# A change to a kernel

A Trainium2 kernel in raw Bass. Each change is traced through the code before it is run; then its result is given, and at the end why.

## The inputs

From the reference program:

~~~python
kernel_name = 'mk_prb_d2_jaxref_r8_58c9eb'
~~~

The reference program's inputs, by name, type and shape:

~~~text
L0_attn_hidden_states: float32 [2, 1024, 128]
L0_attn_q_w: float32 [768, 128]
L0_attn_k_w: float32 [768, 128]
L0_attn_v_w: float32 [192, 128]
L0_attn_a_w: float32 [6, 128]
L0_attn_b_w: float32 [6, 128]
L0_attn_g_w: float32 [192, 128]
L0_attn_o_w: float32 [128, 192]
L0_attn_conv_q_w: float32 [768, 4]
L0_attn_conv_k_w: float32 [768, 4]
L0_attn_conv_v_w: float32 [192, 4]
L0_attn_A_log: float32 [6]
L0_attn_dt_bias: float32 [6]
L0_attn_norm_weight: float32 [192]
L0_ffn_Wqkv: float32 [6, 128, 3072]
L0_ffn_q_scale: float32 [6, 64]
L0_ffn_k_scale: float32 [6, 64]
L0_ffn_Wo: float32 [6, 1024, 128]
L0_ffn_ln_g: float32 [6, 128]
L0_ffn_ln_b: float32 [6, 128]
L0_ffn_W1: float32 [6, 128, 682]
L0_ffn_b1: float32 [6, 682]
L0_ffn_W2: float32 [6, 341, 128]
L0_ffn_b2: float32 [6, 128]
L1_attn_Wq: float32 [128, 128]
L1_attn_bq: float32 [128]
L1_attn_Wk: float32 [128, 128]
L1_attn_bk: float32 [128]
L1_attn_Wv: float32 [128, 128]
L1_attn_bv: float32 [128]
L1_attn_Wo: float32 [128, 128]
L1_attn_bo: float32 [128]
L1_ffn_col_emb: float32 [16, 128]
L1_ffn_gate_w1: float32 [128, 64]
L1_ffn_gate_b1: float32 [64]
L1_ffn_gate_w2: float32 [64, 16]
L1_ffn_gate_b2: float32 [16]
L1_ffn_W_cols: float32 [16, 128, 32]
L1_ffn_b_cols: float32 [16, 32]
L1_ffn_proj_w: float32 [512, 128]
L1_ffn_proj_b: float32 [128]
L1_ffn_ln_g: float32 [128]
L1_ffn_ln_b: float32 [128]
~~~

## The kernel

This version passes the check below. Parts that the changes do not touch are left out, as marked.

~~~python
# ... lines 1 to 4 stand in the diff
F32 = mybir.dt.float32
BF16 = mybir.dt.bfloat16
I32 = mybir.dt.int32
ALU = mybir.AluOpType
ACT = mybir.ActivationFunctionType
AX = mybir.AxisListType.X
P = 128
BATCH, SEQ, D = 2, 1024, 128
NT = BATCH * SEQ // P
TB = SEQ // P
NEG = -1e30
EXP_MAX = 87.0
def buffers(nc, ctx):
    taken = []
    def sb(name, shape, dt=F32):
        return ctx.enter_context(nc.sbuf_tensor(name, shape, dt))
    def ps(name, shape, dt=F32):
        return ctx.enter_context(nc.psum_tensor(name, shape, dt))
    def sem(name):
        taken.append(nc.alloc_semaphore(name))
        return taken[-1]
    def clear():
        if taken:
            nc.clear_and_free_semaphores(taken)
            nc.all_engine_barrier()
    ctx.callback(clear)
    return sb, ps, sem
RSQRT_STEPS = 15
def rsqrt(eng, y, x, tmp, low, shift, done, n, tick):
    def step(ins, k):
        ins.then_inc(done, 1)
        eng.wait_ge(done, n + k)
        eng.sem_inc(tick, 1)
    step(eng.tensor_scalar(x, x, shift, low, ALU.add, ALU.max), 1)
    step(eng.tensor_scalar(y.bitcast(I32), x.bitcast(I32), -0.5, float(0x5F3759DF), ALU.mult, ALU.add), 2)
    step(eng.tensor_scalar(x, x, -0.5, None, ALU.mult), 3)
    for i in range(3):
        step(eng.tensor_tensor(tmp, y, y, ALU.mult), 4 * i + 4)
        step(eng.tensor_tensor(tmp, tmp, x, ALU.mult), 4 * i + 5)
        step(eng.tensor_scalar(tmp, tmp, 1.5, None, ALU.add), 4 * i + 6)
        last = eng.tensor_tensor(y, tmp, y, ALU.mult)
# ... lines 46 to 52 stand in the diff
        st = sb(tag + "_st", [P, NT, 6])
        mv = sb(tag + "_mv", [P, NT, 2])
# ... lines 55 to 63 stand in the diff
                dve.bn_stats(st[:, t, :], x[:, t, :]).then_inc(st_rdy, 1)
            dve.wait_ge(st_rdy, NT)
# ... lines 66 to 88 stand in the diff
                    mm = pe.transpose(tp[g % 2][:, k, :], xn[:, GT * g + k, :], ident[:])
                mm.then_inc(tp_done, 1)
        @block.scalar
        def _(act):
            for g in range(NT // GT):
# ... lines 94 to 100 stand in the diff
        vT = sb("vT", [P, len(VB), BATCH * SEQ])
        gate = sb("gate", [P, NT, VD])
        beta = sb("beta", [P, NT, GH])
        logdecay = sb("logdecay", [P, NT, GH])
        decay = sb("decay", [P, 3, NT, GH])
        rinv = sb("rinv", [P, 2 * GH, NT])
# ... lines 107 to 120 stand in the diff
KD, VD = GH * HK, GH * HV
VB = [(0, 128), (128, VD - 128)]
NBLK = 2 * GH + len(VB)
LEVELS = 7
FIRST, LAST = 4, LEVELS - 1
BLK = 1 << FIRST
PROBS = GH * P // BLK
# ... lines 128 to 143 stand in the diff
        zab = sb("d_zab", [P, NT, 2 * GH])
        za = sb("d_za", [P, NT, GH])
# ... lines 146 to 151 left out
        unit = sb("d_unit", [P, 4 * GH - 1])
        proj = [ps(f"d_proj{i}", [P, SEQ]) for i in range(2)]
# ... lines 154 to 160 stand in the diff
        raw_rdy = sem("d_raw_rdy")
        conv_rdy = sem("d_conv_rdy")
# ... lines 163 to 176 left out
        tick = {e: sem(f"d_tick_{e}") for e in ("pe", "act", "dve", "pool")}
        def rows(f):
            return P if f < 2 * GH else VB[f - 2 * GH][1]
        def convolved(f, b):
            if f < GH:
                return qT[:, f, bass.ds(b * SEQ, SEQ)]
            if f < 2 * GH:
# ... lines 184 to 195 stand in the diff
            pe.wait_ge(init, 1)
            with pe.Fori(0, BATCH) as b:
                for f in range(NBLK):
                    i = b * NBLK + f
                    m = rows(f)
                    pe.wait_ge(conv_rdy, i + 1)
                    pe.sem_inc(tick["pe"], 1)
# ... lines 203 to 207 left out
                    if f >= 2:
# ... lines 209 to 213 left out
                        for c in range(SEQ // 512):
                            mm = pe.matmul(norms[c][0:2 * GH, :], unit[:, 2 * GH - 1 - head:4 * GH - 1 - head],
                                           sqd[f % 2][:, 512 * c:512 * c + 512], start=(head == 0), stop=(head == 2 * GH - 1),
                                           skip_group_check=True)
# ... lines 218 to 335 left out
        def _(pool):
            pool.wait_ge(ssq_rdy, 1)
            flat = rinv[:].rearrange("p f t -> p (f t)")
            rsqrt(pool, flat, ssq[:], rs_tmp[:], 0.0, 1e-6, rinv_step, 0, tick["pool"])
            pool.wait_ge(rinv_step, RSQRT_STEPS)
            pool.tensor_scalar(rinv[:, 0:GH, :], rinv[:, 0:GH, :], float(HK) ** -0.5, None, ALU.mult).then_inc(rinv_rdy, 1)
            pool.wait_ge(rinv_rdy, 1)
def delta_chunks(nc, spare, ident, identb, kqT, vT, gate, beta, logdecay, rinv, decay, dram):
    with ExitStack() as ctx:
        sb, ps, sem = buffers(nc, ctx)
        tri = sb("c_tri", [P, 3, P])
# ... lines 347 to 376 left out
        t_ps = [ps(f"c_tps{a}", [P, 512]) for a in range(2)]
        g_ps = ps("c_gps", [P, 512])
        s_ps = ps("c_sps", [P, 512])
# ... lines 380 to 390 left out
        block = ctx.enter_context(nc.Block())
# ... lines 392 to 400 left out
        def heads(bank, n=P, k=HALF, at=0):
# ... lines 402 to 423 left out
        def _(sp):
            sp.dma_start(tri[:], dram["d_tri"]).then_inc(const_ld, 16)
            sp.dma_start(causal[:], dram["d_causal"]).then_inc(const_ld, 16)
            sp.dma_start(blocks[:], dram["d_blocks"][:, FIRST:LAST, :]).then_inc(const_ld, 16)
            sp.dma_start(eye[:], dram["ident"][0:BLK, 0:BLK].rearrange("(o i) c -> o i c", o=1).broadcast_to([PROBS, BLK, BLK]))\
              .then_inc(const_ld, 16)
            sp.wait_ge(cleared, 1)
            for i in range(2):
                sp.dma_start(rows_of(first_in[i]), inv[0][:]).then_inc(xo_done, 16)
            sp.wait_ge(xo_done, 32)
            for m in range(UNITS):
                sp.wait_ge(amt_rdy, PAIRS * m + PAIRS)
                if m >= 2:
                    sp.wait_ge(bm_ld, 16 * (m - 1))
                sp.dma_start(rows_of(lower_out[m % 2]), amt[m % 3][:, :, 0, :]).then_inc(ao_done, 16)
                sp.wait_ge(ao_done, 16 * (m + 1))
                if m >= 1:
                    sp.wait_ge(bx_rdy, m)
                sp.dma_start(bm[:], diagonal_of(lower_out[m % 2])).then_inc(bm_ld, 16)
                sp.wait_ge(bx_rdy, m + 1)
                if m >= 2:
                    sp.wait_ge(inv_ld, 16 * (m - 1))
                sp.dma_start(diagonal_of(first_in[m % 2]), bx[:]).then_inc(xo_done, 16)
                sp.wait_ge(xo_done, 32 + 16 * (m + 1))
                if m >= 2:
                    sp.wait_ge(u_done, at_level(m - 2, LAST, 1))
                    sp.wait_ge(tt_done, at_turn(m - 2, LAST - 1, 1))
                sp.dma_start(inv[m % 2][:], rows_of(first_in[m % 2])).then_inc(inv_ld, 16)
# ... lines 452 to 734 left out
        def _(pool):
# ... lines 736 to 781 left out
            gates = gate[:].rearrange("p t (h v) -> p t h v", h=GH)
            pool.tensor_tensor(gates, gates, r_q, ALU.mult).then_inc(scaled, 1)
            pool.wait_ge(small_rdy, 4)
            pool.wait_ge(scaled, 1)
            for s in range(-2, UNITS + 1):
# ... lines 787 to 796 left out
                        level(s + 1, l)
# ... lines 798 to 869 stand in the diff
    causal = np.where(t < r, np.float32(NEG), np.float32(0))
    blocks = np.stack([(r // (2 * n) == t // (2 * n)) & (t % (2 * n) >= n) & (r % (2 * n) < n)
                       for n in (1 << l for l in range(LEVELS))], 1).astype(np.float32)
    return np.ascontiguousarray(tri), causal, np.ascontiguousarray(blocks)
def pack_delta_weights(q_w, k_w, v_w, a_w, b_w, g_w, o_w, conv_q_w, conv_k_w, conv_v_w):
    w_qkv = np.ascontiguousarray(np.concatenate([q_w, k_w, v_w], 0).T)
    w_abg = np.ascontiguousarray(np.concatenate([a_w, b_w, g_w], 0).T)
    conv = np.zeros((NBLK * P, KCONV), np.float32)
    conv[0:2 * KD + VD] = np.concatenate([conv_q_w, conv_k_w, conv_v_w], 0)
    wo = np.zeros((len(VB) * P, D), np.float32)
# ... lines 880 to 882 left out
DEPTH, HEADS, DH, WIN = 6, 16, 64, 32
INNER = HEADS * DH
DFF = int(D * 4 * 2 / 3)
HP = HEADS // 2
NWIN = P // WIN
FB = [(0, 128), (128, 128), (256, DFF - 256)]
# ... lines 889 to 895 left out
WPARTS = [(0, 1300), (1300, 2600), (2600, 3900), (3900, NWC)]
TILES = DEPTH * NT
GT = 4
# ... lines 899 to 908 left out
def local_layers(nc, x, h0, ident, identb, dram):
    with ExitStack() as ctx:
        sb, ps, sem = buffers(nc, ctx)
# ... lines 912 to 916 left out
        sq = sb("l_sq", [P, 2, 512])
# ... lines 918 to 923 left out
        qT = [sb(f"l_qT{i}", [P, HP, P]) for i in range(2)]
        kT = sb("l_kT", [P, HP, WIN + 2 * P])
# ... lines 926 to 933 left out
        oT = sb("l_oT", [P, HP, P])
        xt = sb("l_xt", [P, GT, D])
        st = sb("l_st", [P, GT, 6])
        mv = sb("l_mv", [P, GT, 2])
        shift = sb("l_shift", [P, GT])
        xn = sb("l_xn", [P, GT, D])
        xnT = sb("l_xnT", [P, 512])
# ... lines 941 to 944 left out
        A = [ps(f"l_A{i}", [P, 512]) for i in range(2)]
        S = ps("l_S", [P, HEADS, 2 * WIN])
        T = [ps(f"l_T{i}", [P, 512]) for i in range(2)]
        O = [ps(f"l_O{i}", [P, 512]) for i in range(2)]
        const_ld = sem("l_const_ld")
        w_ld = [sem(f"l_w_ld{i}") for i in range(2)]
# ... lines 951 to 957 left out
        s_done, mx_rdy, sd_rdy, e_rdy, rs_sum, rs_rdy, p_rdy = (sem("l_" + s) for s in (
            "s_done", "mx_rdy", "sd_rdy", "e_rdy", "rs_sum", "rs_rdy", "p_rdy"))
        v_done, v_rdy, vw_rdy = (sem("l_" + s) for s in ("v_done", "v_rdy", "vw_rdy"))
        pT_done, pT_rdy, pv_done, oS_rdy, oT_done, oT_rdy, y_done, h_rdy = (sem("l_" + s) for s in (
            "pT_done", "pT_rdy", "pv_done", "oS_rdy", "oT_done", "oT_rdy", "y_done", "h_rdy"))
        x_done, x_rdy, st_rdy, mv_rdy, var_rdy, xn_rdy, xnT_done, xnT_rdy = (sem("l_" + s) for s in (
            "x_done", "x_rdy", "st_rdy", "mv_rdy", "var_rdy", "xn_rdy", "xnT_done", "xnT_rdy"))
        g_done, gl_rdy, a_done, u_rdy, f_done, f_rdy, edge_rdy, side_rdy = (sem("l_" + s) for s in (
            "g_done", "gl_rdy", "a_done", "u_rdy", "f_done", "f_rdy", "edge_rdy", "side_rdy"))
        shift_rdy = sem("l_shift_rdy")
        back_done, back_rdy = sem("l_back_done"), sem("l_back_rdy")
        block = ctx.enter_context(nc.Block())
# ... lines 970 to 977 left out
        def w_need(layer):
            return 16 * len(WPARTS) * (layer // 2 + 1)
# ... lines 980 to 982 left out
        def _(sp):
            def weights(layer, part):
                c0, c1 = WPARTS[part]
                sp.dma_start(wts[layer % 2][:, c0:c1], dram["l_wts"][layer, :, c0:c1]).then_inc(w_ld[layer % 2], 16)
            def tables(layer):
                sp.dma_start(tab[layer % 2][:], dram["l_tables"]).then_inc(tab_ld[layer % 2], 16)
                sp.dma_start(scales[layer % 2][:].rearrange("p a d -> p (a d)"),
                             dram["l_scales"][layer:layer + 1].broadcast_to([P, 4 * DH])).then_inc(tab_ld[layer % 2], 16)
            def spread_values(m):
# ... lines 992 to 997 left out
                for e in range(2):
                    r = DH * e
                    if m % TB:
# ... lines 1001 to 1003 left out
                    if e == 0:
# ... lines 1005 to 1016 stand in the diff
            for n in range(FIRST_SLOT, LAST_SLOT + 1):
# ... lines 1018 to 1027 left out
        def _(pe):
            def project(m, j):
                i = 4 * m + j
                if j == 0:
                    if m % NT == 0:
                        pe.wait_ge(w_ld[(m // NT) % 2], w_need(m // NT))
                    if m >= NT:
                        k = m // GT - 4
                        pe.wait_ge(f_rdy, k + 1)
                        if k % 2 == 1:
                            pe.wait_ge(side_rdy, k // 2 + 1)
                if i >= 2:
                    pe.wait_ge(sq_rdy, i - 1)
                    pe.wait_ge(rope_rdy, i - 1)
                pe.matmul(A[j % 2][:], cols(m), w_of(m)[:, C_QKV + 512 * j:C_QKV + 512 * j + 512],
                          start=True, stop=True).then_inc(pq_done, 1)
# ... lines 1044 to 1249 left out
        def _(act):
# ... lines 1251 to 1297 left out
            def keep_x(k):
                act.wait_ge(x_done, k + 1)
                act.wait_ge(xn_rdy, k)
                act.activation(xt[:].rearrange("p a d -> p (a d)"), O[0][:], ACT.Copy).then_inc(x_rdy, 1)
            def keep_norm(k):
# ... lines 1303 to 1305 left out
                act.activation(xnT[:], O[0][:], ACT.Identity, scale=w[:, C_LN:C_LN + 1], bias=w[:, C_LN + 1:C_LN + 2]).then_inc(xnT_rdy, 1)
            def normed(n, k):
                act.wait_ge(shift_rdy, k + 1)
                act.wait_ge(xnT_done, k)
                for i in range(GT):
                    c = 2 * HEADS + i
                    last = act.activation(xn[:, i, :], xt[:, i, :], ACT.Identity, scale=rn[n % 2][:, c:c + 1], bias=shift[:, i:i + 1])
                last.then_inc(xn_rdy, 1)
            def gelu(k, i):
                cn = FB[i][1]
                act.wait_ge(g_done, 3 * k + i + 1)
                act.wait_ge(u_rdy, 3 * k)
# ... lines 1318 to 1325 stand in the diff
                act.activation(H[0:DH, b, c:c + 512], banks[g][0:DH, :], ACT.Copy).then_inc(h0_rdy, 1)
            for n in range(FIRST_SLOT, LAST_SLOT + 1):
                if group_at(n, 3) is not None:
                    gelu(group_at(n, 3), 2)
                if has(n + 2):
# ... lines 1331 to 1337 stand in the diff
                    keep_pT(n - 1, 1)
                    keep_pT(n - 1, 0)
# ... lines 1340 to 1599 left out
def local_layer_constants():
# ... lines 1601 to 1606 left out
    scale = np.concatenate([base[None, :] ** power[:, None]] * 2, -1).astype(np.float32)
# ... lines 1608 to 1613 left out
    first = (np.arange(2)[None, :, None] == 1) & (np.arange(P)[:, None, None] < WIN) & (j < WIN)
# ... lines 1615 to 1623 left out
    for f, (c0, cn) in enumerate(FB):
# ... lines 1625 to 1631 left out
AH, AD = 16, D // 16
SPAN = 3 * P
# ... lines 1634 to 1640 stand in the diff
        wo = sb("a_wo", [P, D])
        bias = sb("a_bias", [P, 2 * QUADS])
        bias_q = sb("a_bias_q", [P, QUADS])
        row_b = sb("a_row_b", [P, 2, D])
        mask = sb("a_mask", [P, SPAN])
        qT = sb("a_qT", [P, QUADS, NT * P])
        kT = sb("a_kT", [P, QUADS, NT * P])
# ... lines 1648 to 1651 left out
        oS = sb("a_oS", [P, 512])
# ... lines 1653 to 1662 stand in the diff
            "pv_done oS_rdy ot_done inv_rdy on_rdy onT_done onT_rdy y_done x_rdy").split())
        NC = NT * P // 512
        loads = ((w[:], "a_w"), (wo[:], "a_wo"), (bias[:], "a_bias"), (mask[:], "a_mask"))
# ... lines 1666 to 1671 stand in the diff
        def near(t):
            return -1 if t % TB else 0, 1 if t % TB < TB - 1 else 0
# ... lines 1674 to 1676 left out
        def around(t):
            lo, hi = near(t)
# ... lines 1679 to 1687 stand in the diff
                j, g = h // GROUP, h % GROUP
                r, (c0, c1) = slice(VW * g, VW * g + VW), cols(t)
                n = AH * t + h
                if n >= GROUP:
                    pe.wait_ge(mx_rdy, n - GROUP + 1)
# ... lines 1693 to 1789 left out
            def weights(t, h):
                c0, c1 = cols(t)
                if t >= RING:
                    past = t - RING
                    act.wait_ge(pv_done, 2 * (past + near(past)[1]) + (1 if h < AH // 2 else 2))
                act.wait_ge(t_done, AH * t + h + 1)
                act.activation(pT[t % RING][:, h, c0:c1], t_ps[h % 2][:, c0:c1], ACT.Exp).then_inc(p_rdy, 1)
# ... lines 1797 to 1872 left out
        def _(pool):
            pool.memset(v[:], 1.0).then_inc(init, 1)
            pool.wait_ge(w_ld, LOADED)
            pool.tensor_tensor(x[:], x[:], row_b[:, 1:2, :].to_broadcast([P, NT, D]), ALU.add).then_inc(bo_rdy, 1)
            def clear(t, j):
                lo, hi = near(t)
                heads = slice(GROUP * j, GROUP * j + GROUP)
                pool.wait_ge(p_rdy, AH * t + GROUP * j + GROUP)
                if lo == -1:
                    part = pT[t % RING][:, heads, 0:P]
                    last = pool.affine_select(out=part, in_=part, pattern=[[0, GROUP], [1, P]], compare_op=ALU.is_ge, fill=0.0,
                                              base=0, channel_multiplier=-1)
                if hi == 1:
                    part = pT[t % RING][:, heads, 2 * P:3 * P]
                    last = pool.affine_select(out=part, in_=part, pattern=[[0, GROUP], [-1, P]], compare_op=ALU.is_ge, fill=0.0,
                                              base=0, channel_multiplier=1)
                last.then_inc(sel_rdy, 1)
            for t in range(NT):
                for j in range(QUADS):
                    clear(t, j)
def pack_attention_weights(Wq, Wk, Wv, Wo, bq, bk):
    def spread(m):
# ... lines 1895 to 1905 left out
NCOL, NNEU = 16, 32
# ... lines 1907 to 1924 stand in the diff
        xsq = sb("m_xsq", [P, NT, D])
        xss, xrs, xtm = (sb("m_" + n, [P, NT]) for n in ("xss", "xrs", "xtm"))
        hT = sb("m_hT", [GATE_H + 1, NT * P])
        cT = sb("m_cT", [P, CB, NT * P])
        sg, lg, ex, ca = (sb("m_" + n, [P, NT, NCOL]) for n in ("sg", "lg", "ex", "ca"))
# ... lines 1930 to 1934 left out
        mv = sb("m_mv", [P, NT, 2])
        var, rstd, rtm, shift, magic = (sb("m_" + n, [P, NT]) for n in ("var", "rstd", "rtm", "shift", "magic"))
        gp = [ps(f"m_gp{i}", [P, 512]) for i in range(4)]
# ... lines 1938 to 1947 stand in the diff
        NGELU = NG * (1 + CB)
# ... lines 1949 to 1957 stand in the diff
        def row(i, n):
# ... lines 1959 to 1968 stand in the diff
                  .then_inc(stored, 16)
            sp.wait_ge(stored, 16 * NG)
        @block.tensor
        def _(pe):
            def project(n, lhs, m, g):
                if n >= 4:
                    pe.wait_ge(g_rdy, n - 3)
                pe.matmul(gp[n % 4][0:m, :], lhs, xnT[:, 512 * g:512 * g + 512], start=True, stop=True).then_inc(g_done, 1)
# ... lines 1977 to 1986 left out
            def mix(g):
                pe.wait_ge(comb_rdy, CB * (g + 1))
                if g >= 2:
                    pe.wait_ge(y_rdy, g - 1)
                for k in range(4):
                    t = 4 * g + k
                    for c in range(CB):
# ... lines 1994 to 2007 stand in the diff
            mm.then_inc(gat_done, 1)
            pe.wait_ge(embT_rdy, 1)
            for t in range(NT):
                mm = pe.matmul(sim[:, t, :], xnT[:, P * t:P * t + P], embT[:], start=True, stop=True, skip_group_check=True)
            mm.then_inc(sim_done, 1)
            for g in range(1, NG):
                columns(g)
            pe.wait_ge(g_rdy, NGELU)
            pe.wait_ge(step, MIX_STEPS)
            for g in range(NG):
# ... lines 2018 to 2024 stand in the diff
                if g + 1 < NG:
                    spread_out(g + 1)
# ... lines 2027 to 2037 stand in the diff
                act.activation(cT[:, c, 512 * g:512 * g + 512], gp[n % 4][:], ACT.Gelu, bias=bcol[:, c:c + 1]).then_inc(g_rdy, 1)
            for g in range(NG):
                act.wait_ge(g_done, g + 1)
                act.activation(hT[0:GATE_H, 512 * g:512 * g + 512], gp[g][0:GATE_H, :], ACT.Gelu, bias=bcol[0:GATE_H, CB:CB + 1])\
                   .then_inc(g_rdy, 1)
            for c in range(CB):
                column(NG + c)
            act.wait_ge(embT_done, 1)
            act.activation(embT[:], yp[0][:, 0:NCOL], ACT.Copy).then_inc(embT_rdy, 1)
# ... lines 2047 to 2049 left out
            act.activation(sg[:], sg[:], ACT.Exp, scale=-1.0).then_inc(act_step, 1)
# ... lines 2051 to 2054 left out
            for g in range(NG):
                act.wait_ge(wT_done, g + 1)
                act.activation(wT[:, 512 * g:512 * g + 512], gp[g][:], ACT.Copy).then_inc(wT_rdy, 1)
            for a, (g0, g1) in enumerate(PARTS):
                act.wait_ge(shift_rdy, a + 1)
                for t in range(4 * g0, 4 * g1):
                    act.activation(y[:, t, :], y[:, t, :], ACT.Identity, bias=shift[:, t:t + 1], scale=rstd[:, t:t + 1]).then_inc(z_rdy, 1)
        @block.vector
        def _(dve):
            dve.tensor_tensor(xsq[:], xn[:], xn[:], ALU.mult).then_inc(xss_rdy, 1)
# ... lines 2065 to 2071 stand in the diff
            dve.wait_ge(xss_rdy, 1)
            dve.tensor_reduce(xss[:], xsq[:], AX, ALU.add).then_inc(xss_rdy, 1)
            dve.wait_ge(ers_step, RSQRT_STEPS)
            dve.tensor_scalar(emb[:], emb[:], ers[:], None, ALU.mult).then_inc(ers_step, 1)
# ... lines 2076 to 2081 left out
            dve.wait_ge(gat_done, 1)
            link(dve.tensor_scalar(sg[:], gat[:], -EXP_MAX, None, ALU.max))
            dve.wait_ge(sim_done, 1)
            dve.wait_ge(xrs_step, RSQRT_STEPS)
# ... lines 2086 to 2156 left out
        def _(pool):
            pool.wait_ge(ess_rdy, 1)
            rsqrt(pool, ers[:], ess[:], etm[:], 1e-24, 0.0, ers_step, 0, ptick)
# ... lines 2160 to 2166 stand in the diff
def pack_mixture_weights(W_cols, b_cols, gate_b1, gate_w2, gate_b2, proj_w, proj_b, ln_g, ln_b):
    w = np.ascontiguousarray(W_cols.transpose(1, 0, 2).reshape(D, NCOL * NNEU))
    pw = np.ascontiguousarray(proj_w.reshape(CB, P, D).transpose(1, 0, 2))
    bcol = np.zeros((P, CB + 1), np.float32)
    bcol[:, 0:CB] = b_cols.reshape(CB, P).T
    bcol[0:GATE_H, CB] = gate_b1
    return w, pw, bcol, np.concatenate([gate_w2, gate_b2[None]]), np.concatenate([proj_b, ln_g, ln_b])[None]
def mixture_constants():
    block, col = np.arange(P)[:, None] // STRIP, np.arange(P)[:, None] % STRIP
    spread = (NCOL // CB * block + np.arange(P)[None, :] // NNEU == col).astype(np.float32)
    return spread, np.arange(NCOL, 0, -1, dtype=np.float32)[None]
def program(nc, dram):
    with ExitStack() as ctx:
        sb, ps, sem = buffers(nc, ctx)
        x = sb("x", [P, NT, D])
        xn = sb("xn", [P, NT, D])
# ... lines 2183 to 2202 stand in the diff
           L0_ffn_b2, L1_attn_Wq, L1_attn_bq, L1_attn_Wk, L1_attn_bk, L1_attn_Wv, L1_attn_bv, L1_attn_Wo, L1_attn_bo,
           L1_ffn_col_emb, L1_ffn_gate_w1, L1_ffn_gate_b1, L1_ffn_gate_w2, L1_ffn_gate_b2, L1_ffn_W_cols, L1_ffn_b_cols,
           L1_ffn_proj_w, L1_ffn_proj_b, L1_ffn_ln_g, L1_ffn_ln_b):
    import concourse.bacc as bacc
    from concourse.bass_utils import run_bass_kernel_spmd
    import ml_dtypes
    A = np.ascontiguousarray
    bf16 = ml_dtypes.bfloat16
    w_qkv, w_abg, w_conv, wo = pack_delta_weights(*[A(a) for a in (
        L0_attn_q_w, L0_attn_k_w, L0_attn_v_w, L0_attn_a_w, L0_attn_b_w, L0_attn_g_w, L0_attn_o_w,
        L0_attn_conv_q_w, L0_attn_conv_k_w, L0_attn_conv_v_w)])
    tri, causal, blocks = delta_constants()
# ... lines 2215 to 2220 left out
    m_w, m_pw, m_bcol, m_gw2, m_rows = pack_mixture_weights(*[A(a) for a in (
        L1_ffn_W_cols, L1_ffn_b_cols, L1_ffn_gate_b1, L1_ffn_gate_w2, L1_ffn_gate_b2, L1_ffn_proj_w, L1_ffn_proj_b, L1_ffn_ln_g, L1_ffn_ln_b)])
    m_spread, m_order = mixture_constants()
# ... lines 2224 to 2233 left out
    dram = {k: nc.dram_tensor("in_" + k, a.shape, mybir.dt.from_np(a.dtype), kind="ExternalInput").ap() for k, a in arrays.items()}
# ... lines 2235 to 2238 left out
~~~

## The check

Each version is built for the chip and then run in the instruction-level simulator with its race detector on. The run must end, and the outputs must be finite and agree with the reference within bounds. A version can fail by a data race, a semaphore race, a deadlock, NaN or inf, wrong values, a read of memory that it has not written, or a refusal by the build. The simulator fills memory that was never written with NaN and refuses most reads of bytes that still belong to an earlier tile.

## Change 1, to the kernel above

~~~diff
--- before.py
+++ after.py
@@ -1,4 +1,5 @@
 from contextlib import ExitStack
+from dataclasses import dataclass
 import numpy as np
 import concourse.bass as bass
 from concourse import mybir
@@ -46,7 +47,7 @@
         if i < 2:
             step(last, 4 * i + 7)
     last.then_inc(done, 1)
-def normalise(nc, x, xn, xnT, ident, tag):
+def normalise(nc, x, xn, xnT, ident, tag, begin_loads):
     GT = 4
     with ExitStack() as ctx:
         sb, ps, sem = buffers(nc, ctx)
@@ -55,9 +56,12 @@
         rstd = sb(tag + "_rstd", [P, NT])
         tmp = sb(tag + "_tmp", [P, NT])
         tp = [ps(f"{tag}_tp{i}", [P, GT, P]) for i in range(2)]
-        st_rdy, mv_rdy, rs_rdy, centred, xn_rdy, tp_done, xnT_rdy, tick = (sem(f"{tag}_{s}") for s in (
-            "st_rdy", "mv_rdy", "rs_rdy", "centred", "xn_rdy", "tp_done", "xnT_rdy", "tick"))
+        st_rdy, mv_rdy, rs_rdy, xn_rdy, tp_done, xnT_rdy, tick = (sem(f"{tag}_{s}") for s in (
+            "st_rdy", "mv_rdy", "rs_rdy", "xn_rdy", "tp_done", "xnT_rdy", "tick"))
         block = ctx.enter_context(nc.Block())
+        @block.sync
+        def _(sp):
+            begin_loads(sp)
         @block.vector
         def _(dve):
             for t in range(NT):
@@ -66,23 +70,14 @@
             for t in range(NT):
                 dve.bn_aggr(mv[:, t, :], st[:, t, :]).then_inc(mv_rdy, 1)
             dve.wait_ge(mv_rdy, NT)
-            for g in range(NT // GT):
-                s = slice(GT * g, GT * g + GT)
-                dve.tensor_tensor(xn[:, s, :], x[:, s, :], mv[:, s, 0:1].to_broadcast([P, GT, D]), ALU.subtract).then_inc(centred, 1)
+            rsqrt(dve, rstd[:], mv[:, :, 1], tmp[:], 0.0, 1e-5, rs_rdy, 0, tick)
             dve.wait_ge(rs_rdy, RSQRT_STEPS)
-            for g in range(NT // GT):
-                s = slice(GT * g, GT * g + GT)
-                dve.wait_ge(centred, g + 1)
-                dve.tensor_tensor(xn[:, s, :], xn[:, s, :],
-                                  rstd[:, s].rearrange("p (t o) -> p t o", o=1).to_broadcast([P, GT, D]), ALU.mult).then_inc(xn_rdy, 1)
-        @block.gpsimd
-        def _(pool):
-            pool.wait_ge(mv_rdy, NT)
-            rsqrt(pool, rstd[:], mv[:, :, 1], tmp[:], 0.0, 1e-5, rs_rdy, 0, tick)
+            for t in range(NT):
+                dve.tensor_scalar(xn[:, t, :], x[:, t, :], mv[:, t, 0:1], rstd[:, t:t + 1], ALU.subtract, ALU.mult).then_inc(xn_rdy, 1)
         @block.tensor
         def _(pe):
             for g in range(NT // GT):
-                pe.wait_ge(xn_rdy, g + 1)
+                pe.wait_ge(xn_rdy, GT * g + GT)
                 if g >= 2:
                     pe.wait_ge(xnT_rdy, g - 1)
                 for k in range(GT):
@@ -94,7 +89,7 @@
                 act.wait_ge(tp_done, g + 1)
                 act.activation(xnT(GT * g, GT), tp[g % 2][:].rearrange("p t q -> p (t q)"), ACT.Copy).then_inc(xnT_rdy, 1)
             act.wait_ge(xnT_rdy, NT // GT)
-def gated_delta(nc, x, xn, ident, identb, dram):
+def gated_delta(nc, x, xn, ident, identb, dram, load_inputs):
     with ExitStack() as ctx:
         sb, ps, sem = buffers(nc, ctx)
         kqT = sb("kqT", [P, 2, GH, BATCH * SEQ])
@@ -107,14 +102,32 @@
         cleared = sem("cleared")
         with ExitStack() as first:
             xnT = first.enter_context(nc.sbuf_tensor("xnT", [P, BATCH, KCONV - 1 + SEQ], F32))
+            wsb, _, wsem = buffers(nc, first)
+            w_qkv = wsb("d_w_qkv", [P, 2 * KD + VD])
+            w_abg = wsb("d_w_abg", [P, 2 * GH + VD])
+            w_conv = wsb("d_w_conv", [P, NBLK, KCONV])
+            dt_bias = wsb("d_dt_bias", [P, GH])
+            a_log = wsb("d_a_log", [P, GH])
+            tri = wsb("d_tri", [P, 3, P])
+            w_ld = wsem("d_w_ld")
+            def load_weights(sp):
+                for dst, src in ((w_qkv[:], dram["d_w_qkv"]), (w_abg[:], dram["d_w_abg"]), (w_conv[:], dram["d_w_conv"]),
+                                 (dt_bias[:], dram["d_dt_bias"].broadcast_to([P, GH])),
+                                 (a_log[:], dram["d_a_log"].broadcast_to([P, GH])), (tri[:], dram["d_tri"])):
+                    sp.dma_start(dst, src).then_inc(w_ld, 16)
             with nc.Block() as block:
-                @block.vector
-                def _(dve):
-                    dve.memset(xnT[:, :, 0:KCONV - 1], 0.0)
-                    dve.memset(vT[:], 0.0).then_inc(cleared, 1)
-                    dve.wait_ge(cleared, 1)
-            normalise(nc, x, xn, lambda t, n: xnT[:, t // TB, KCONV - 1 + P * (t % TB):KCONV - 1 + P * (t % TB + n)], ident, "n0")
-            delta_inputs(nc, ident, xnT, kqT[:, 1], kqT[:, 0], vT, gate, (beta, logdecay), rinv, decay, dram)
+                @block.sync
+                def _(sp):
+                    load_inputs(sp)
+                @block.gpsimd
+                def _(pool):
+                    pool.memset(xnT[:, :, 0:KCONV - 1], 0.0)
+                    pool.memset(vT[:], 0.0).then_inc(cleared, 1)
+                    pool.wait_ge(cleared, 1)
+            normalise(nc, x, xn, lambda t, n: xnT[:, t // TB, KCONV - 1 + P * (t % TB):KCONV - 1 + P * (t % TB + n)], ident, "n0",
+                      load_weights)
+            delta_inputs(nc, ident, xnT, kqT[:, 1], kqT[:, 0], vT, gate, (beta, logdecay), rinv, decay,
+                         (w_qkv, w_abg, w_conv, dt_bias, a_log, tri, w_ld))
         delta_chunks(nc, x[:].rearrange("p t d -> p (t d)"), ident, identb, kqT, vT, gate, beta, logdecay, rinv, decay, dram)
         delta_outputs(nc, x, ident, gate, dram)
 GH, HK, HV, KCONV = 6, 128, 32, 4
@@ -128,16 +141,11 @@
 SMALL = NT * GH
 SERIES = range(15, 1, -2)
 GATE_G = 13 + len(SERIES)
-def delta_inputs(nc, ident, xnT, qT, kT, vT, gate, beta, rinv, decay, dram):
+def delta_inputs(nc, ident, xnT, qT, kT, vT, gate, beta, rinv, decay, weights):
     beta, logdecay = beta
     with ExitStack() as ctx:
         sb, ps, sem = buffers(nc, ctx)
-        w_qkv = sb("d_w_qkv", [P, 2 * KD + VD])
-        w_abg = sb("d_w_abg", [P, 2 * GH + VD])
-        w_conv = sb("d_w_conv", [P, NBLK, KCONV])
-        dt_bias = sb("d_dt_bias", [P, GH])
-        a_log = sb("d_a_log", [P, GH])
-        tri = sb("d_tri", [P, 3, P])
+        w_qkv, w_abg, w_conv, dt_bias, a_log, tri, w_ld = weights
         conv = [sb(f"d_conv{i}", [P, SEQ]) for i in range(2)]
         sqd = [sb(f"d_sqd{i}", [P, SEQ]) for i in range(2)]
         rs_tmp = sb("d_rs_tmp", [P, 2 * GH * NT])
@@ -154,7 +162,6 @@
         norms = [ps(f"d_norms{i}", [P, 512]) for i in range(2)]
         zp = [ps(f"d_zp{i}", [P, 512]) for i in range(2)]
         sums = norms[1]
-        w_ld = sem("d_w_ld")
         init = sem("d_init")
         unit_rdy = sem("d_unit_rdy")
         proj_done = sem("d_proj_done")
@@ -184,12 +191,6 @@
                 return kT[:, f - GH, bass.ds(b * SEQ, SEQ)]
             return vT[0:rows(f), f - 2 * GH, bass.ds(b * SEQ, SEQ)]
         block = ctx.enter_context(nc.Block())
-        @block.sync
-        def _(sp):
-            for dst, src in ((w_qkv[:], dram["d_w_qkv"]), (w_abg[:], dram["d_w_abg"]), (w_conv[:], dram["d_w_conv"]),
-                             (dt_bias[:], dram["d_dt_bias"].broadcast_to([P, GH])),
-                             (a_log[:], dram["d_a_log"].broadcast_to([P, GH])), (tri[:], dram["d_tri"])):
-                sp.dma_start(dst, src).then_inc(w_ld, 16)
         @block.tensor
         def _(pe):
             pe.wait_ge(w_ld, 96)
@@ -798,72 +799,81 @@
                 if has(s - 1):
                     gated(s - 1)
 def delta_outputs(nc, x, ident, og, dram):
+    PAIR, QUAD = 2, 4
     with ExitStack() as ctx:
         sb, ps, sem = buffers(nc, ctx)
-        nw = sb("o_nw", [P, VD])
+        nw = sb("o_nw", [P, len(VB)])
         wo = sb("o_wo", [P, len(VB), D])
         sq = [sb(f"o_sq{i}", [P, VD]) for i in range(2)]
         ms = sb("o_ms", [P, NT])
         rstd = sb("o_rstd", [P, NT])
         tmp = sb("o_tmp", [P, NT])
-        on = [sb(f"o_on{i}", [P, VD]) for i in range(2)]
-        oT = [sb(f"o_oT{i}", [P, len(VB), P]) for i in range(2)]
-        tp = [ps(f"o_tp{i}", [P, 512]) for i in range(2)]
-        yp = [ps(f"o_yp{i}", [P, 512]) for i in range(2)]
-        x_ld, w_ld, ms_rdy, rs_rdy, on_rdy, tp_done, oT_rdy, y_done, x_rdy, tick = (sem("o_" + s) for s in (
-            "x_ld", "w_ld", "ms_rdy", "rs_rdy", "on_rdy", "tp_done", "oT_rdy", "y_done", "x_rdy", "tick"))
+        oT = [sb(f"o_oT{i}", [P, PAIR, len(VB), P]) for i in range(3)]
+        tp = [ps(f"o_tp{i}", [P, PAIR, len(VB), P]) for i in range(3)]
+        yp = [ps(f"o_yp{i}", [P, QUAD, D]) for i in range(NT // QUAD)]
+        x_ld, w_ld, wo_rdy, ms_rdy, rs_rdy, tp_done, oT_rdy, y_done, x_rdy, tick = (sem("o_" + s) for s in (
+            "x_ld", "w_ld", "wo_rdy", "ms_rdy", "rs_rdy", "tp_done", "oT_rdy", "y_done", "x_rdy", "tick"))
         block = ctx.enter_context(nc.Block())
         @block.sync
         def _(sp):
-            sp.dma_start(nw[:], dram["d_nw"].broadcast_to([P, VD])).then_inc(w_ld, 16)
             sp.dma_start(wo[:], dram["d_wo"]).then_inc(w_ld, 16)
-        @block.scalar
-        def _(act):
-            act.dma_start(x[:], dram["x"].rearrange("(t p) d -> p t d", p=P)).then_inc(x_ld, 16)
+            for c, (c0, cn) in enumerate(VB):
+                sp.dma_start(nw[0:cn, c:c + 1], dram["d_nw"][:, c0:c0 + cn].rearrange("o d -> d o")).then_inc(w_ld, 16)
+            sp.dma_start(x[:], dram["x"].rearrange("(t p) d -> p t d", p=P)).then_inc(x_ld, 16)
+        @block.vector
+        def _(dve):
             for t in range(NT):
                 if t >= 2:
-                    act.wait_ge(ms_rdy, t - 1)
-                act.activation(sq[t % 2][:], og[:, t, :], ACT.Square, scale=float(VD) ** -0.5, accum_out=ms[:, t:t + 1]).then_inc(ms_rdy, 1)
-            for t in range(NT):
-                act.wait_ge(tp_done, t + 1)
-                for c, (c0, cn) in enumerate(VB):
-                    last = act.activation(oT[t % 2][0:cn, c, :], tp[t % 2][0:cn, P * c:P * c + P], ACT.Copy)
-                last.then_inc(oT_rdy, 1)
-        @block.gpsimd
-        def _(pool):
-            pool.wait_ge(ms_rdy, NT)
-            rsqrt(pool, rstd[:], ms[:], tmp[:], 0.0, 1e-5, rs_rdy, 0, tick)
-        @block.vector
-        def _(dve):
-            dve.wait_ge(w_ld, 32)
+                    dve.wait_ge(ms_rdy, t - 1)
+                dve.tensor_tensor_reduce(sq[t % 2][:], og[:, t, :], og[:, t, :], 1.0 / VD, 0.0, ALU.mult, ALU.add,
+                                         accum_out=ms[:, t:t + 1]).then_inc(ms_rdy, 1)
             dve.wait_ge(rs_rdy, RSQRT_STEPS)
             dve.wait_ge(x_ld, 16)
             for t in range(NT):
-                if t >= 2:
-                    dve.wait_ge(tp_done, t - 1)
-                dve.scalar_tensor_tensor(on[t % 2][:], og[:, t, :], rstd[:, t:t + 1], nw[:], ALU.mult, ALU.mult).then_inc(on_rdy, 1)
-                if t >= 1:
-                    dve.wait_ge(y_done, t)
-                    dve.tensor_tensor(x[:, t - 1, :], x[:, t - 1, :], yp[(t - 1) % 2][:, 0:D], ALU.add).then_inc(x_rdy, 1)
-            dve.wait_ge(y_done, NT)
-            dve.tensor_tensor(x[:, NT - 1, :], x[:, NT - 1, :], yp[(NT - 1) % 2][:, 0:D], ALU.add).then_inc(x_rdy, 1)
+                dve.wait_ge(y_done, QUAD * (t // QUAD) + QUAD)
+                dve.scalar_tensor_tensor(x[:, t, :], yp[t // QUAD][:, t % QUAD, :], rstd[:, t:t + 1], x[:, t, :], ALU.mult, ALU.add)\
+                   .then_inc(x_rdy, 1)
             dve.wait_ge(x_rdy, NT)
+        @block.gpsimd
+        def _(pool):
+            pool.wait_ge(w_ld, 16 * (1 + len(VB)))
+            for c, (c0, cn) in enumerate(VB):
+                pool.tensor_scalar(wo[0:cn, c, :], wo[0:cn, c, :], nw[0:cn, c:c + 1], None, ALU.mult).then_inc(wo_rdy, 1)
+            pool.wait_ge(ms_rdy, NT)
+            rsqrt(pool, rstd[:], ms[:], tmp[:], 0.0, 1e-5, rs_rdy, 0, tick)
+        @block.scalar
+        def _(act):
+            for u in range(NT // PAIR):
+                act.wait_ge(tp_done, u + 1)
+                if u >= 3:
+                    act.wait_ge(y_done, PAIR * (u - 2))
+                for c, (c0, cn) in enumerate(VB):
+                    last = act.activation(oT[u % 3][0:cn, :, c, :], tp[u % 3][0:cn, :, c, :], ACT.Copy)
+                last.then_inc(oT_rdy, 1)
         @block.tensor
         def _(pe):
-            pe.wait_ge(w_ld, 32)
-            for t in range(NT):
-                pe.wait_ge(on_rdy, t + 1)
-                if t >= 2:
-                    pe.wait_ge(oT_rdy, t - 1)
-                for c, (c0, cn) in enumerate(VB):
-                    mm = pe.transpose(tp[t % 2][0:cn, P * c:P * c + P], on[t % 2][:, c0:c0 + cn], ident[:])
+            def turn(u):
+                if u >= 3:
+                    pe.wait_ge(oT_rdy, u - 2)
+                for k in range(PAIR):
+                    for c, (c0, cn) in enumerate(VB):
+                        mm = pe.transpose(tp[u % 3][0:cn, k, c, :], og[:, PAIR * u + k, c0:c0 + cn], ident[:])
                 mm.then_inc(tp_done, 1)
-                pe.wait_ge(oT_rdy, t + 1)
-                if t >= 2:
-                    pe.wait_ge(x_rdy, t - 1)
-                for c, (c0, cn) in enumerate(VB):
-                    mm = pe.matmul(yp[t % 2][:, 0:D], oT[t % 2][0:cn, c, :], wo[0:cn, c, :], start=(c == 0), stop=(c == 1))
-                mm.then_inc(y_done, 1)
+            def project(u):
+                pe.wait_ge(oT_rdy, u + 1)
+                for k in range(PAIR):
+                    t = PAIR * u + k
+                    for c, (c0, cn) in enumerate(VB):
+                        mm = pe.matmul(yp[t // QUAD][:, t % QUAD, :], oT[u % 3][0:cn, k, c, :], wo[0:cn, c, :], start=(c == 0),
+                                       stop=(c == 1), skip_group_check=True)
+                    mm.then_inc(y_done, 1)
+            turn(0)
+            turn(1)
+            pe.wait_ge(wo_rdy, len(VB))
+            for u in range(NT // PAIR):
+                if u + 2 < NT // PAIR:
+                    turn(u + 2)
+                project(u)
 def delta_constants():
     r, t = np.arange(P)[:, None], np.arange(P)[None, :]
     tri = np.stack([r <= t, r > t, np.ones((P, P), bool)], 1).astype(np.float32)
@@ -1005,12 +1015,10 @@
                         sp.dma_start(vw[p][r:r + DH, 3, :], vn[p][DH:P, e, :]).then_inc(vw_rdy, 16)
                     else:
                         sp.dma_start(vw[p][r:r + DH, 1, :], vn[p][0:DH, e, :]).then_inc(vw_rdy, 16)
-            weights(0, 0)
+            for part in range(4):
+                weights(0, part)
             tables(0)
-            weights(0, 1)
             sp.dma_start(maskb[:], dram["l_mask"]).then_inc(const_ld, 16)
-            for part in (2, 3):
-                weights(0, part)
             tables(1)
             for part in range(4):
                 weights(1, part)
@@ -1318,8 +1326,6 @@
                 act.activation(gl[0:cn, i, :], O[i % 2][0:cn, :], ACT.Gelu,
                                bias=wts[(k // 4) % 2][0:cn, C_B1 + i:C_B1 + i + 1]).then_inc(gl_rdy, 1)
             banks = (T[0], T[1], O[0], O[1])
-            act.wait_ge(w_ld[0], w_need(0))
-            act.wait_ge(w_ld[1], w_need(1))
             for g in range(4):
                 b, c = group_cols(g)
                 act.wait_ge(h0_done, g + 1)
@@ -1331,7 +1337,7 @@
                     square(n + 2, 1)
                 if group_at(n, 2) is not None:
                     k = group_at(n, 2)
-                    if k % 4 == 0 and k >= 8:
+                    if k % 4 == 0:
                         act.wait_ge(w_ld[(k // 4) % 2], w_need(k // 4))
                     keep_norm(k)
                 if has(n - 1):
@@ -1634,7 +1640,7 @@
 QUADS, GROUP = 4, 4
 VW, VS = 32, 16
 RING = 3
-def windowed_attention(nc, x, xnT, ident, dram):
+def windowed_attention(nc, x, xn, xnT, ident, dram, load_mixture):
     with ExitStack() as ctx:
         sb, ps, sem = buffers(nc, ctx)
         w = sb("a_w", [P, 2 * QUADS + 1, D])
@@ -1653,10 +1659,6 @@
         inv = sb("a_inv", [P, AH])
         on = sb("a_on", [P, D])
         onT = sb("a_onT", [P, P])
-        s_ps = [ps(f"a_s{i}", [P, 512]) for i in range(GROUP)]
-        t_ps = [ps(f"a_t{i}", [P, 512]) for i in range(2)]
-        m_ps = ps("a_m", [P, 512])
-        o_ps = ps("a_o", [P, 512])
         (w_ld, init, bo_rdy, bq_rdy, proj_done, q_rdy, k_rdy, v_done, v_rdy, s_done, mx_rdy, nm_done, qa_rdy, t_done, p_rdy, sel_rdy,
          pv_done, oS_rdy, ot_done, inv_rdy, on_rdy, onT_done, onT_rdy, y_done, x_rdy) = (sem("a_" + s) for s in (
             "w_ld init bo_rdy bq_rdy proj_done q_rdy k_rdy v_done v_rdy s_done mx_rdy nm_done qa_rdy t_done p_rdy sel_rdy "
@@ -1666,6 +1668,15 @@
         LOADED = 16 * (len(loads) + 1)
         TURNED, VALUED = 2, 4
         STEPS = NT + VALUED
+        def load_weights(sp):
+            for dst, name in loads:
+                sp.dma_start(dst, dram[name]).then_inc(w_ld, 16)
+            sp.dma_start(row_b[:].rearrange("p a d -> p (a d)"), dram["a_row_b"].broadcast_to([P, 2 * D])).then_inc(w_ld, 16)
+        normalise(nc, x, xn, lambda t, n: xnT[:, P * t:P * (t + n)], ident, "n1", load_weights)
+        s_ps = [ps(f"a_s{i}", [P, 512]) for i in range(GROUP)]
+        t_ps = [ps(f"a_t{i}", [P, 512]) for i in range(2)]
+        m_ps = ps("a_m", [P, 512])
+        o_ps = ps("a_o", [P, 512])
         block = ctx.enter_context(nc.Block())
         def has(t):
             return 0 <= t < NT
@@ -1679,9 +1690,7 @@
             return slice(P * (t + lo), P * (t + hi + 1))
         @block.sync
         def _(sp):
-            for dst, name in loads:
-                sp.dma_start(dst, dram[name]).then_inc(w_ld, 16)
-            sp.dma_start(row_b[:].rearrange("p a d -> p (a d)"), dram["a_row_b"].broadcast_to([P, 2 * D])).then_inc(w_ld, 16)
+            load_mixture(sp)
         @block.tensor
         def _(pe):
             def scores(t, h):
@@ -1907,18 +1916,44 @@
 GATE_H = D // 2
 CB = NCOL * NNEU // P
 STRIP = P // CB
-def column_mixture(nc, x, xn, xnT, ident, dram):
+@dataclass
+class Mixture:
+    w: object
+    pw: object
+    gw1: object
+    gw2: object
+    bcol: object
+    rows: object
+    emb: object
+    spread: object
+    order: object
+    loaded: object
+    load: object
+def mixture_weights(nc, ctx, dram):
+    sb, ps, sem = buffers(nc, ctx)
+    w = sb("m_w", [P, CB * P])
+    pw = sb("m_pw", [P, CB, D])
+    gw1 = sb("m_gw1", [P, GATE_H])
+    gw2 = sb("m_gw2", [GATE_H + 1, NCOL])
+    bcol = sb("m_bcol", [P, CB + 1])
+    rows = sb("m_rows", [P, 3, D])
+    emb = sb("m_emb", [NCOL, D])
+    spread = sb("m_spread", [P, P])
+    order = sb("m_order", [P, NCOL])
+    loaded = sem("m_loaded")
+    def load(sp):
+        for dst, name in ((gw1[:], "m_gw1"), (w[:], "m_w"), (bcol[:], "m_bcol"), (emb[:], "m_emb"), (gw2[:], "m_gw2"),
+                          (pw[:], "m_pw"), (spread[:], "m_spread")):
+            sp.dma_start(dst, dram[name]).then_inc(loaded, 16)
+        sp.dma_start(order[:], dram["m_order"].broadcast_to([P, NCOL])).then_inc(loaded, 16)
+        sp.dma_start(rows[:].rearrange("p a d -> p (a d)"), dram["m_rows"].broadcast_to([P, 3 * D])).then_inc(loaded, 16)
+    return Mixture(w, pw, gw1, gw2, bcol, rows, emb, spread, order, loaded, load)
+def column_mixture(nc, x, xn, xnT, ident, dram, mixture):
     with ExitStack() as ctx:
         sb, ps, sem = buffers(nc, ctx)
-        w = sb("m_w", [P, CB * P])
-        pw = sb("m_pw", [P, CB, D])
-        gw1 = sb("m_gw1", [P, GATE_H])
-        gw2 = sb("m_gw2", [GATE_H + 1, NCOL])
-        bcol = sb("m_bcol", [P, CB + 1])
-        rows = sb("m_rows", [P, 3, D])
-        emb = sb("m_emb", [NCOL, D])
-        spread = sb("m_spread", [P, P])
-        order = sb("m_order", [P, NCOL])
+        w, pw, gw1, gw2, bcol = mixture.w, mixture.pw, mixture.gw1, mixture.gw2, mixture.bcol
+        rows, emb, spread, order, loaded = mixture.rows, mixture.emb, mixture.spread, mixture.order, mixture.loaded
+        LOADED = 16 * 9
         embT = sb("m_embT", [P, NCOL])
         esq = sb("m_esq", [NCOL, D])
         ess, ers, etm = (sb("m_" + n, [NCOL, 1]) for n in ("ess", "ers", "etm"))
@@ -1938,10 +1973,10 @@
         sim = ps("m_sim", [P, NT, NCOL])
         gat = ps("m_gat", [P, NT, NCOL])
         yp = [ps(f"m_yp{i}", [P, 512]) for i in range(2)]
-        (first_ld, gate_ld, late_ld, emb_step, ess_rdy, ers_step, embT_done, embT_rdy, xss_rdy, xrs_step, g_done, g_rdy, sim_done, gat_done,
+        (emb_step, ess_rdy, ers_step, embT_done, embT_rdy, xss_rdy, xrs_step, g_done, g_rdy, sim_done, gat_done,
          step, act_step, wT_done, wT_rdy, sp_done, comb_rdy, y_done, biased, y_rdy, st_rdy, mv_rdy, rs_step, shift_rdy, z_rdy, out_step,
          out_rdy, stored, init, ptick) = (sem("m_" + s) for s in (
-            "first_ld gate_ld late_ld emb_step ess_rdy ers_step embT_done embT_rdy xss_rdy xrs_step g_done g_rdy sim_done gat_done "
+            "emb_step ess_rdy ers_step embT_done embT_rdy xss_rdy xrs_step g_done g_rdy sim_done gat_done "
             "step act_step wT_done wT_rdy sp_done comb_rdy y_done biased y_rdy st_rdy mv_rdy rs_step shift_rdy z_rdy out_step "
             "out_rdy stored init ptick").split())
         NG = NT * P // 512
@@ -1949,9 +1984,6 @@
         MIX_EX, MIX_STEPS = 7, 15
         ROOTS = 11
         PARTS = ((0, 3), (3, 4))
-        first = ((gw1[:], "m_gw1"), (w[:], "m_w"), (bcol[:], "m_bcol"))
-        gates = ((emb[:], "m_emb"), (gw2[:], "m_gw2"))
-        late = ((pw[:], "m_pw"), (spread[:], "m_spread"))
         block = ctx.enter_context(nc.Block())
         def over(small, n):
             return small.rearrange("p (t o) -> p t o", o=1).to_broadcast([P, small.shape[1], n])
@@ -1959,10 +1991,6 @@
             return rows[:, i:i + 1, :].to_broadcast([P, n, D])
         @block.sync
         def _(sp):
-            for dst, name in first:
-                sp.dma_start(dst, dram[name]).then_inc(first_ld, 16)
-            for dst, name in late:
-                sp.dma_start(dst, dram[name]).then_inc(late_ld, 16)
             for g in range(NG):
                 sp.wait_ge(out_rdy, g + 1)
                 sp.dma_start(dram["out"].rearrange("(t p) d -> p t d", p=P)[:, 4 * g:4 * g + 4, :], x[:, 4 * g:4 * g + 4, :])\
@@ -1994,14 +2022,13 @@
                         mm = pe.matmul(yp[g % 2][:, D * k:D * k + D], cT[:, c, P * t:P * t + P], pw[:, c, :], start=(c == 0),
                                        stop=(c == CB - 1), skip_group_check=True)
                 mm.then_inc(y_done, 1)
-            pe.wait_ge(first_ld, 16 * len(first))
+            pe.wait_ge(loaded, LOADED)
             for g in range(NG):
                 project(g, gw1[:], GATE_H, g)
             columns(0)
             pe.wait_ge(ers_step, RSQRT_STEPS + 1)
             pe.transpose(yp[0][:, 0:NCOL], emb[:], ident[0:NCOL, 0:NCOL]).then_inc(embT_done, 1)
             pe.wait_ge(g_rdy, NG)
-            pe.wait_ge(gate_ld, 16 * (len(gates) + 2))
             pe.wait_ge(init, 1)
             for t in range(NT):
                 mm = pe.matmul(gat[:, t, :], hT[:, P * t:P * t + P], gw2[:], start=True, stop=True, skip_group_check=True)
@@ -2018,7 +2045,6 @@
                 for k in range(4):
                     mm = pe.transpose(gp[g][:, P * k:P * k + P], strips[:, 4 * g + k, :, :].rearrange("p a b -> p (a b)"), ident[:])
                 mm.then_inc(wT_done, 1)
-            pe.wait_ge(late_ld, 16 * len(late))
             pe.wait_ge(wT_rdy, NG)
             spread_out(0)
             for g in range(NG):
@@ -2027,11 +2053,7 @@
                 mix(g)
         @block.scalar
         def _(act):
-            for dst, name in gates:
-                act.dma_start(dst, dram[name]).then_inc(gate_ld, 16)
-            act.dma_start(order[:], dram["m_order"].broadcast_to([P, NCOL])).then_inc(gate_ld, 16)
-            act.dma_start(rows[:].rearrange("p a d -> p (a d)"), dram["m_rows"].broadcast_to([P, 3 * D])).then_inc(gate_ld, 16)
-            act.wait_ge(first_ld, 16 * len(first))
+            act.wait_ge(loaded, LOADED)
             def column(n):
                 g, c = (n - NG) // CB, (n - NG) % CB
                 act.wait_ge(g_done, n + 1)
@@ -2065,7 +2087,7 @@
             dve.memset(hT[GATE_H:GATE_H + 1, :], 1.0)
             dve.memset(strips[:], 0.0)
             dve.memset(magic[:], float(0x5F3759DF - (1 << 30) - (1 << 22))).then_inc(init, 1)
-            dve.wait_ge(gate_ld, 16 * (len(gates) + 2))
+            dve.wait_ge(loaded, LOADED)
             dve.tensor_tensor(esq[:], emb[:], emb[:], ALU.mult).then_inc(emb_step, 1)
             dve.wait_ge(emb_step, 1)
             dve.tensor_reduce(ess[:], esq[:], AX, ALU.add).then_inc(ess_rdy, 1)
@@ -2160,7 +2182,7 @@
             pool.wait_ge(ers_step, RSQRT_STEPS)
             pool.wait_ge(xss_rdy, 2)
             rsqrt(pool, xrs[:], xss[:], xtm[:], 1e-24, 0.0, xrs_step, 0, ptick)
-            pool.wait_ge(gate_ld, 16 * (len(gates) + 2))
+            pool.wait_ge(loaded, LOADED)
             pool.wait_ge(xrs_step, RSQRT_STEPS)
             pool.tensor_tensor(xn[:], xn[:], row(0, NT), ALU.add).then_inc(biased, 1)
             pool.tensor_tensor(x[:], x[:], row(2, NT), ALU.add).then_inc(biased, 1)
@@ -2183,20 +2205,18 @@
         ident = sb("ident", [P, P])
         identb = sb("identb", [P, P], BF16)
         loaded = sem("loaded")
-        with nc.Block() as block:
-            @block.sync
-            def _(sp):
-                for dst, src in ((x[:], dram["x"].rearrange("(t p) d -> p t d", p=P)), (ident[:], dram["ident"]),
-                                 (identb[:], dram["identb"])):
-                    sp.dma_start(dst, src).then_inc(loaded, 16)
-                sp.wait_ge(loaded, 48)
-        gated_delta(nc, x, xn, ident, identb, dram)
+        def load_inputs(sp):
+            for dst, src in ((x[:], dram["x"].rearrange("(t p) d -> p t d", p=P)), (ident[:], dram["ident"]),
+                             (identb[:], dram["identb"])):
+                sp.dma_start(dst, src).then_inc(loaded, 16)
+            sp.wait_ge(loaded, 48)
+        gated_delta(nc, x, xn, ident, identb, dram, load_inputs)
         local_layers(nc, x, xn, ident, identb, dram)
         with ExitStack() as second:
             xnT = second.enter_context(nc.sbuf_tensor("xnT2", [P, NT * P], F32))
-            normalise(nc, x, xn, lambda t, n: xnT[:, P * t:P * (t + n)], ident, "n1")
-            windowed_attention(nc, x, xnT, ident, dram)
-            column_mixture(nc, x, xn, xnT, ident, dram)
+            mixture = mixture_weights(nc, second, dram)
+            windowed_attention(nc, x, xn, xnT, ident, dram, mixture.load)
+            column_mixture(nc, x, xn, xnT, ident, dram, mixture)
 def kernel(L0_attn_hidden_states, L0_attn_q_w, L0_attn_k_w, L0_attn_v_w, L0_attn_a_w, L0_attn_b_w, L0_attn_g_w, L0_attn_o_w,
            L0_attn_conv_q_w, L0_attn_conv_k_w, L0_attn_conv_v_w, L0_attn_A_log, L0_attn_dt_bias, L0_attn_norm_weight,
            L0_ffn_Wqkv, L0_ffn_q_scale, L0_ffn_k_scale, L0_ffn_Wo, L0_ffn_ln_g, L0_ffn_ln_b, L0_ffn_W1, L0_ffn_b1, L0_ffn_W2,
~~~

### Trace

1. Hunks in order.
- A `dataclass` import is added.
- `normalise` gains `begin_loads` on SP and drops `centred` and its Pool block. `rsqrt` moves to DVE, `xn_rdy` counts per tile, and PE waits `GT * g + GT`.
- `gated_delta` takes the six weight tiles and `w_ld` into `first`, runs `load_inputs` on SP, and moves two memsets to Pool.
- `delta_inputs` receives the weights and loses its SP block.
- `delta_outputs` is rewritten: `nw` [P, 2], three `oT`/`tp` slots, four `yp`, and a new `wo_rdy`.
- `local_layers` reorders the SP loads, removes two ACT waits on `w_ld`, and widens one.
- `windowed_attention` calls `normalise`, allocates PSUM afterwards, and loads the mixture weights.
- `Mixture` uses one semaphore `loaded` (144) in place of `first_ld`, `gate_ld` and `late_ld`.
- `program` passes the loaders down.

2. `normalise`, DVE. Does `rsqrt` damage the mean? Its x is `mv[:, :, 1]`, rewritten in place, and `mv[:, t, 0:1]` is untouched. Steps raise `rs_rdy` by 3 + 3·4 = 15, and each step waits for the previous one. `dve.wait_ge(rs_rdy, RSQRT_STEPS)` covers the last write of `rstd` before it serves as a pointer scalar, and `dve.wait_ge(mv_rdy, NT)` covers the means. Both pointer scalars are fp32, meeting the shared-dtype rule. The seed step writes an int32 view; the Trainium skill's "VectorE: DVE Perf Modes" gives fp32 internal compute, so the seed is rounded, and three Newton rounds follow. (x − mean)·rstd is the earlier formula.

3. `normalise`, PE. g=0 waits `xn_rdy` ≥ 4 (tiles 0–3), g=1 waits 8, g=3 waits 16 = NT. All 16 increments come from DVE. The `tp` reuse wait on `xnT_rdy` is unchanged.

4. Loads in flight across blocks. `w_ld` gets 6·16 = 96 and PE keeps `pe.wait_ge(w_ld, 96)`. Can the `clear()` of `normalise` reset it? It clears only its own `taken`. `d_w_ld` belongs to `first`, whose exit follows `delta_inputs`. The tiles are allocated before those of `normalise` and stay live, so nothing aliases them. `x` and `ident` are awaited by `sp.wait_ge(loaded, 48)` in the block before `normalise`. That hand-over, like the next one, rests on the block boundary, whose mechanics the Trainium skill does not say.

5. Pool memsets. The first, on `xnT[:, :, 0:3]`, carries no increment; the second raises `cleared`. Is the first finished? The Trainium skill's "GPSIMD Engine Reference" says core k serves its 16 partitions of each instruction in turn and completion joins all eight cores. The regions are disjoint from each other and from ACT's writes at column 3 onward. PE reads `xnT` two blocks later, from column 3 onward, behind the `all_engine_barrier()` in the `clear()` of `normalise`. `cleared` still ends at 1 for `sp.wait_ge(cleared, 1)`.

6. `delta_outputs` space and shape. Each `tp` holds 2·2·128·4 = 2048 B and each `yp` 4·128·4 = 2048 B, so 3 + 4 = 7 of 8 banks. VD = 192 and VB = (0,128), (128,64). `w_ld` gets 16 + 2·16 = 48, and Pool waits `16 * (1 + len(VB))` = 48. `nw[64:128, 1]` is never written and never read, since Pool uses `0:cn`. The `nw` DMA is `"o d -> d o"` with a last dim of size 1, one element per partition. How the builder treats it, and the signature of `tensor_tensor_reduce`, are not in the printed lines.

7. Arithmetic. Before: (og·rstd·nw)ᵀ contracted with `wo`. Now `wo` rows are scaled by `nw` per contraction row, and `rstd`, a per-token factor on the output partition, is applied afterwards: `yp * rstd + x`. `ms` = Σ og²/VD matches Square with scale VD^-0.5, provided the 1/VD argument scales the product. The `scalar_tensor_tensor` has one PSUM tensor input, which is legal. Pool operands are SBUF only.

8. `tp` and `oT` rings. PE order: turn 0, turn 1, then turn 2, project 0, turn 3, project 1, up to project 7.
- turn(3) rewrites `tp[0]` after `oT_rdy` ≥ 1, ACT's copy of u=0. turn(7) rewrites `tp[1]` after ≥ 5, the copy of u=4.
- ACT u=3 rewrites `oT[0]` after `y_done` ≥ 2, the end of project(0). u=7 waits 10, which is project(4), the last reader of `oT[1]`.
- Cycle? ACT u=3 needs turn(3) and project(0), which need only `oT_rdy` ≥ 1 from ACT. ACT u=7 needs turn(7) and project(4), which need ≥ 5, so each wait points backwards.
- Both copies of one u run on ACT's FIFO queue, with the increment on the second. Partitions 64–127 of c=1 are neither written nor read.
- `pe.wait_ge(wo_rdy, 2)` precedes the first matmul.

9. `yp` banks. Four groups share a bank, each starting with `start=(c == 0)`. The Trainium skill's "PSUM — Partial Sum Buffer" says a first matmul clears the bank's bits, not its data. Tile t's two matmuls are adjacent, so no group is open when the next starts, and finished columns survive. Does DVE read a bank PE still writes? t=0 waits `y_done` ≥ 4, t=5 waits 8, t=15 waits 16, so the whole bank is done and PE never returns to it.

10. Remaining DVE order there. `sq[t % 2]` reuse waits `ms_rdy` ≥ t − 1. Pool waits `ms_rdy` ≥ 16 before `rsqrt`, and DVE waits `rs_rdy` ≥ 15 and `x_ld` ≥ 16 before touching `x`. The reload of `x` only changes queue. `og` is read-only here.

11. `local_layers`. The removed ACT waits guarded `wts`. k=0 now waits `w_ld[0]` ≥ 64 and k=4 waits `w_ld[1]` ≥ 64, both full counts of four parts; k=8 waits 128 as before. Printed ACT readers are `keep_norm(k)` at stage 2 and `gelu(k, 2)` at stage 3, so layer k//4 is read after its wait. ACT lines 1251–1297 are left out, as are other uses of `tab_ld`. The SP reordering changes no count.

12. Attention and mixture. `a_w_ld` totals 5·16 = 80 = `LOADED`, with waits unchanged. PSUM is allocated after the two banks of `normalise` are freed: 4 + 2 + 1 + 1 = 8. Mixture: 7 + 2 = 9 DMAs give 144. PE, ACT, DVE and Pool each wait 144 before their first printed weight read, and PE's single wait covers `gw2`, `pw` and `spread`. `m_loaded` is cleared only when `second` exits. The mixture tiles add about 7 KiB per partition during attention; the total cannot be formed from the printed lines.

13. Weighing. No printed line gives a race, an unmet wait or an unwritten read. What stays open is unseen: a build refusal over the new DVE instruction, the `nw` DMA or SBUF space, then an ACT weight read in the omitted lines. The riskiest new access is DVE reading `yp[t // QUAD]` while PE projects, closed by `dve.wait_ge(y_done, QUAD * (t // QUAD) + QUAD)`. The version is expected to pass.

Verdict before the run: it passes the check (chance of passing: 66 in 100).

### Result

The version passed the check. It also gave the right result on a Trainium2 chip.

## Why change 1 passed

A near version failed with a data race:

~~~text
PsumBankConflict: PSUM bank conflict (core 0): DVE READ(o_yp0) and the earlier PE WRITE(o_yp0) both use PSUM bank 3, partitions 0-31, and nothing orders them: the earlier instruction is PE instruction #1810 and engine DVE is only synchronized with PE instructions through #1801.
Prior Instruction I-6881 :  PE Matmult out=[dt.float32@o_yp0_set+384:[[512, 128], [1, 128]]] in=[dt.float32@o_wo_set:[[256, 128], [1, 128]], dt.float32@o_oT1_set+256:[[512, 128], [1, 128]]] start_tensor_calc=True stop_tensor_calc=False tile_size=(128, 128) tile_position=(0, 0) 
[cut]
~~~

From that version to this one:

~~~diff
--- before.py
+++ after.py
@@ -831,5 +831,5 @@
             dve.wait_ge(x_ld, 16)
             for t in range(NT):
-                dve.wait_ge(y_done, t + 1)
+                dve.wait_ge(y_done, QUAD * (t // QUAD) + QUAD)
                 dve.scalar_tensor_tensor(x[:, t, :], yp[t // QUAD][:, t % QUAD, :], rstd[:, t:t + 1], x[:, t, :], ALU.mult, ALU.add)\
                    .then_inc(x_rdy, 1)
~~~

The weakest place is the packing of four tiles into one PSUM bank in `delta_outputs`: `yp = [ps(f"o_yp{i}", [P, QUAD, D]) ...]` gives each `yp` 4·128·4 = 2048 B per partition, one bank. The Trainium skill's "PSUM — Partial Sum Buffer" states the deciding rule: two engines on one bank × quadrant collide even at different columns, so the guard goes by bank.

PE raises `y_done` once per tile. `dve.wait_ge(y_done, QUAD * (t // QUAD) + QUAD)` holds tiles 0–3 until 4, 4–7 until 8, 8–11 until 12, 12–15 until 16. Matmuls complete in program order by that page, so the bank is finished, and PE does not return to a `yp` after its four tiles.

The near version waits `t + 1`, which covers only the tile's own columns. Its message names DVE READ(o_yp0) against PE WRITE(o_yp0) in bank 3. I-6881 writes at `+384` = 3·128, tile 3, from `o_oT1_set+256` (u=1, k=1), with `start_tensor_calc=True`, so c=0. The reader is likely t=0, released at `y_done` ≥ 1, while tile 3 needs 4.

The earlier kernel held one tile per bank, `yp[t % 2]`, so a per-tile wait sufficed, with `x_rdy` guarding reuse. No chip run of the near version is shown; the page reports error 1004 and wrong reads for such overlap.

The trace in hindsight. Step 9 decided it: it asked whether DVE reads a bank PE still writes and closed it with the waits 4, 8 and 16. Step 13 named that read as the riskiest access and that line as its guard. The last sentence of step 5 was false: `sp.wait_ge(cleared, 1)` stands in `delta_chunks`, which is not passed the `cleared` of `gated_delta`, so that wait is not on the semaphore that the moved memset raises. The slip did not affect the verdict.

Steps 4 and 5 rested on block-boundary ordering. Steps 6 and 7 guessed at the `nw` DMA and the arguments of `tensor_tensor_reduce`. Steps 11 and 12 rested on left-out lines (ACT weight reads, other `w_ld` waits, SBUF total). The pass settles the build doubts and reported no race there; the correct chip result supports the 1/VD reading.

To carry over. When a change packs several matmul outputs into one PSUM bank, check that the reading engine's wait counts to the last matmul into that bank, not only to the one that wrote its own columns, unless the later matmuls into that bank wait for the read.
